# A change to a kernel

A Trainium2 kernel in raw Bass. Each change is traced through the code before it is run; then its result is given, and at the end why.

## The inputs

From the reference program:

~~~python
kernel_name = 'mk_flamingo_gated_d2_seqx_r8_fbb3c4'
~~~

The reference program's inputs, by name, type and shape:

~~~text
x: float32 [16, 128, 256]
ctx_2048: float32 [16, 128, 256]
g_xattn: float32 [2]
g_ffn: float32 [2]
L0_ffn_W_syn: float32 [1024, 256]
L0_ffn_b_syn: float32 [1024]
L0_ffn_W_out: float32 [256, 1024]
L0_ffn_b_out: float32 [256]
L0_ffn_gamma: float32 [256]
L0_ffn_beta: float32 [256]
L1_xattn_ssm_kernel: float32 [16, 256]
L1_xattn_D: float32 [16]
L1_ffn_gate_w: float32 [64, 256]
L1_ffn_w_gate_up: float32 [64, 352, 256]
L1_ffn_w_down: float32 [64, 256, 176]
L1_ffn_ws_gate_up: float32 [704, 256]
L1_ffn_ws_down: float32 [256, 352]
~~~

## The kernel

This version passes the check below. Parts that the changes do not touch are left out, as marked.

~~~python
import concourse.bass as bass
from concourse import mybir
from contextlib import ExitStack
def build(nc, x, ctxn, ctxT, ctxH, toep, gates_in, wsynT, woutT, bsyn, bout, gamma, beta, ssm_D,
          gateT, wexp, wd1, wsgu, wsd, out):
    f32, bf16, i32, u32 = mybir.dt.float32, mybir.dt.bfloat16, mybir.dt.int32, mybir.dt.uint32
    ALU = mybir.AluOpType
    ACT = mybir.ActivationFunctionType
    AX = mybir.AxisListType
    P = 128
    NT = 16
    D = 256
    N = 1024
    NH, HD = 16, 8
    NPR = HD * (HD + 1) // 2
    TOPK = 102
    ROUNDS = 5
    AIM, NEAR = TOPK - 4, TOPK - 8
    FAR = 60.0
    SIG = 13.3
    DENS = N * 0.1755
    NTD = 8
    T = NT * P
    E = 64
    K = 6
    F = 176
    F1 = F - P
    GU = 368
    CAP = 256
    ROW = 272
    CT, CE, CW = D, D + 1, D + 1 + K
    FS = [(0, P), (P, P), (2 * P, 96)]
    FSH = 352
    MAXB = 96
    NPAIR = NT // 2
    xs_rows = nc.dram_tensor("xs_rows", (E * T + P, ROW), f32, kind="Internal").ap()
    rows_v = xs_rows[0:E * T, :].rearrange("(e c) d -> e c d", c=T)
    acc = [nc.dram_tensor(f"acc{i}", (T + P, D), f32, kind="Internal").ap() for i in range(4)]
    with ExitStack() as ctx:
        def sb(name, shape, dt=f32):
            return ctx.enter_context(nc.sbuf_tensor(name, shape, dt))
        def sem(name):
            return ctx.enter_context(nc.semaphore(name))
        X = sb("X", [P, NT, D])
        Z = sb("Z", [P, NT * N])
        z = Z[:, :].rearrange("p (t n) -> p t n", n=N)
        wraw = Z[:, 0:4 * N].rearrange("p (a n) -> p a n", a=4)
        prods = Z[:, 8448:8448 + 4096].rearrange("p (a n) -> p a n", a=2)
        kv = Z[:, 12544:12544 + 4 * NT * NPR].rearrange("p (a m b r) -> p a m b r", a=2, m=2, b=NT)
        H2 = sb("H2", [P, NT, D])
        OT = H2[:, :, :].rearrange("p b (c d) -> p (b c) d", c=2).rearrange("p (l b) d -> p l b d", l=2)
# ... lines 52 to 61 left out
        ctxT_s = sb("ctxT_s", [P, 2, 2, P])
        ctxH_s = sb("ctxH_s", [P, 2, 2, NT, HD])
        toep_s = sb("toep_s", [P, 2, 2, P])
        tdiag = sb("tdiag", [P, 2, P])
# ... lines 66 to 70 left out
        bet_b = sb("bet_b", [P, D])
        D_b = sb("D_b", [P, NH])
        ident = sb("ident", [P, P])
        onesf = sb("onesf", [P, P])
        neghalf = sb("neghalf", [P, NT])
# ... lines 76 to 104 left out
        H = Z[:, 0:NT * ROW].rearrange("p (t d) -> p t d", t=NT)
# ... lines 106 to 172 left out
        psum = ctx.enter_context(nc.psum_tensor("psum", [P, 8, 512], f32))
        banks = [psum[:, i, :] for i in range(8)]
        pT, pA, pC, pY = banks[0:2], banks[2:4], banks[4:6], banks[6:8]
        r_turn, r_log = banks[0], banks[1]
# ... lines 177 to 186 left out
        tg_ready = sem("tg_ready")
        var_ready = sem("var_ready")
        rstd_ready = sem("rstd_ready")
        qn_ready = sem("qn_ready")
        sc_done = sem("sc_done")
        smax_ready = sem("smax_ready")
        attn_ready = sem("attn_ready")
        v_scaled = sem("v_scaled")
        pv_done = sem("pv_done")
        x1_done = sem("x1_done")
        hs_ready = sem("hs_ready")
        hT_full = sem("hT_full")
        hT_ready = sem("hT_ready")
        z_done = sem("z_done")
        z_ready = sem("z_ready")
        h2b_done = sem("h2b_done")
        thr_ready = sem("thr_ready")
        cnt_done = sem("cnt_done")
        masked = sem("masked")
        max_done = sem("max_done")
        bad_ready = sem("bad_ready")
        bad_done = sem("bad_done")
        hid_ready = sem("hid_ready")
        hidT_full = sem("hidT_full")
        hidT_ready = sem("hidT_ready")
        o_done = sem("o_done")
        y0_done = sem("y0_done")
        yn_ready = sem("yn_ready")
        qs_ready = sem("qs_ready")
        qT_full = sem("qT_full")
        qT_ready = sem("qT_ready")
        tdiag_ready = sem("tdiag_ready")
        kv_ready = sem("kv_ready")
        conv_done = sem("conv_done")
        prod_done = sem("prod_done")
        o3_ready = sem("o3_ready")
        o3T_done = sem("o3T_done")
        x3_done = sem("x3_done")
        out_done = sem("out_done")
        v_step = sem("v_step")
        p_step = sem("p_step")
        l_step = sem("l_step")
        gate_in = sem("gate_in")
        ws_in = sem("ws_in")
        xhid_ready = sem("xhid_ready")
        load_done = sem("load_done")
        c_done = sem("c_done")
        filled = sem("filled")
        h_ready = sem("h_ready")
        rT_full = sem("rT_full")
        rT_ready = sem("rT_ready")
        logits_done = sem("logits_done")
        negmax_ready = sem("negmax_ready")
        exp_done = sem("exp_done")
        mask_ready = sem("mask_ready")
        rank_done = sem("rank_done")
        slots_ready = sem("slots_ready")
        scattered = sem("scattered")
        sgu_done = sem("sgu_done")
        ssilu_done = sem("ssilu_done")
        shid_ready = sem("shid_ready")
        sy_done = sem("sy_done")
        base_ready = sem("base_ready")
        xT_full = sem("xT_full")
        xT_ready = sem("xT_ready")
        guA_done = sem("guA_done")
        guC_done = sem("guC_done")
        silA_done = sem("silA_done")
        silC_done = sem("silC_done")
        y_done = sem("y_done")
        y_ready = sem("y_ready")
# ... lines 258 to 286 left out
        def alone(eng, name):
            eng.sem_inc(tick[name], 1)
        block = ctx.enter_context(nc.Block())
        def bc(ap, n):
            return ap.rearrange("(a n) -> a n", a=1).to_broadcast([P, n])
        @block.sync
        def _(sp):
# ... lines 294 to 298 left out
            def load_ctx(b, par):
                sp.dma_start(ctx_s[:, par, :], ctxn[b]).then_inc(ctx_in[par], 16)
                sp.dma_start(ctxT_s[:, par], ctxT[b].rearrange("(k p) s -> p k s", p=P)).then_inc(ctx_in[par], 16)
            load_ctx(0, 0)
            load_ctx(1, 1)
            with sp.Fori(1, NT // 2) as i:
                for par in range(2):
                    b = 2 * i + par
                    sp.wait_ge(sc_done, b - 1)
                    sp.wait_ge(v_scaled, b - 1)
                    alone(sp, "sp")
                    load_ctx(b, par)
            def load_head(h, par):
                sp.dma_start(ctxH_s[:, par].rearrange("p l b i -> p (l b i)"), ctxH[h]).then_inc(head_in[par], 16)
                sp.dma_start(toep_s[:, par].rearrange("p c l -> p (c l)"), toep[h]).then_inc(head_in[par], 16)
            load_head(0, 0)
            load_head(1, 1)
            with sp.Fori(1, NH // 2) as i:
                for par in range(2):
                    h = 2 * i + par
                    sp.wait_ge(kv_ready, h - 1)
                    sp.wait_ge(conv_done, h - 1)
                    alone(sp, "sp")
                    load_head(h, par)
            sp.dma_start(gate_sb[:, :, :], gateT).then_inc(gate_in, 16)
            sp.dma_start(wsd_sb[:, 0:2, :], wsd[0:2 * P, :].rearrange("(c p) d -> p c d", p=P)).then_inc(ws_in, 16)
            sp.dma_start(wsd_sb[0:96, 2, :], wsd[2 * P:FSH, :]).then_inc(ws_in, 16)
            sp.wait_ge(o_done, NT)
            sp.dma_start(wsgu_sb, wsgu).then_inc(ws_in, 16)
            def load_weights(e, s, done):
                sp.dma_start(w_sb[:, s, :], wexp[e]).then_inc(done, 16)
                sp.dma_start(wd1_sb[:, s, :], wd1[e]).then_inc(done, 16)
            def load_rows(e, s):
                sp.dma_start(xs_sb[:, s].rearrange("p b d -> p (b d)"),
                             rows_v[e, 0:CAP, :].rearrange("(p b) d -> p (b d)", b=2)).then_inc(xs_in[s], 16)
            sp.wait_ge(o3_ready, NH)
            for s in range(4):
                load_weights(s, s, w_in[s])
            sp.wait_ge(scattered, 16 * NT * K)
            for s in range(4):
                load_rows(s, s)
            with sp.Fori(1, E // 4) as i:
                for s in range(4):
                    e = 4 * i + s
                    sp.wait_ge(tok_ready, e - 3)
                    sp.wait_ge(y_done, e - 3)
                    load_rows(e, s)
                    load_weights(e, s, w_in[s])
            sp.wait_ge(ov_ready, 1)
            sp.wait_ge(y_ready, E)
            n = sp.value_load(nov_i[0:1, 0:1], min_val=1, max_val=MAXB)
            with sp.Fori(0, n) as b:
                e = sp.value_load(eb_i[0:1, 0, bass.ds(b, 1)], min_val=0, max_val=E - 1)
                row = sp.value_load(eb_i[0:1, 1, bass.ds(b, 1)], min_val=0, max_val=E * T - P)
                sp.wait_ge(o_yr, b + 1)
                alone(sp, "sp")
                sp.dma_start(xs_sb[:, 0, 0, :], xs_rows[bass.ds(row, P), :]).then_inc(o_x, 16)
                load_weights(e, 0, o_w)
            sp.wait_ge(o_yr, n + 1)
            alone(sp, "sp")
            for q in range(2):
                for j in range(2):
                    if (q, j) == (0, 0):
                        sp.wait_ge(o_add, 16 * n)
                        alone(sp, "sp")
                    sp.wait_ge(added[q][j], 16 * (E // 2))
            for c in range(4):
                for q in range(2):
                    for j in range(2):
                        sp.dma_start(back[:, 2 * q + j, 4 * c:4 * c + 4, :],
                                     acc[2 * q + j][c * 4 * P:(c + 1) * 4 * P, :].rearrange("(t p) d -> p t d", p=P)).then_inc(back_in[c], 16)
# ... lines 370 to 374 left out
        def _(pool):
            pool.memset(ident[:, :], 0.0)
            pool.memset(onesf[:, :], 1.0)
            pool.memset(neghalf[:, :], -0.5).then_inc(p_step, 1)
            pool.wait_ge(p_step, 1)
            pool.affine_select(out=ident[:, :], in_=ident[:, :], compare_op=ALU.not_equal, fill=1.0,
                               base=0, pattern=[[-1, P]], channel_multiplier=1)
            pool.iota(iota9[:, :], pattern=[[1, 9]], base=0, channel_multiplier=0,
                      allow_small_or_imprecise_dtypes=True).then_inc(consts, 1)
            def pow_half(n):
                pool.wait_ge(var_ready, n)
                pool.tensor_tensor(rstd[:, :], mv[:, :, 1], neghalf[:, :], ALU.pow).then_inc(rstd_ready, 1)
# ... lines 387 to 419 left out
            def products(h, par, i, first):
                pool.wait_ge(head_in[par], 32 * i + 32)
                if not first:
                    pool.wait_ge(conv_done, h - 1)
                at = 0
                for d in range(HD):
                    m = pool.tensor_tensor(kv[:, par, :, :, at:at + HD - d], ctxH_s[:, par, :, :, 0:HD - d],
                                           ctxH_s[:, par, :, :, d:HD], ALU.mult)
                    at += HD - d
                m.then_inc(kv_ready, 1)
            pool.wait_ge(hid_ready, NT)
            products(0, 0, 0, True)
            products(1, 1, 0, True)
            with pool.Fori(1, NH // 2) as i:
                products(2 * i, 0, i, False)
                products(2 * i + 1, 1, i, False)
# ... lines 436 to 457 left out
            def add_rows(i, s, first):
                e, turn = 4 * i + s, 2 * i + s // 2
                pool.wait_ge(y_ready, e + 1)
                alone(pool, "pool")
                for j in range(2):
                    if not (first and s < 2):
                        pool.wait_ge(added[s % 2][j], 16 * turn)
                        alone(pool, "pool")
                    pool.indirect_dma_start(
                        out=acc[2 * (s % 2) + j][:, :], out_offset=bass.IndirectOffsetOnAxis(ap=toki[:, s, j:j + 1], axis=0),
                        in_=y_sb[:, s, j, :], in_offset=None, compute_op=ALU.add).then_inc(added[s % 2][j], 16)
# ... lines 469 to 483 left out
        def _(pe):
            pe.wait_ge(consts, 1)
            pe.wait_ge(wabs_ready, 1)
            pe.matmul(psum[:, 7, 0:2], onesf[:, :], wabs[:, :], start=True, stop=True).then_inc(wsum_done, 1)
            def scores(b, par, i, first):
                pe.wait_ge(ctx_in[par], 32 * i + 32)
                pe.wait_ge(qn_ready, b + 1)
                if not first:
                    pe.wait_ge(attn_ready, b - 1)
                for e in range(2):
                    m = pe.matmul(psum[:, par, e * D:(e + 1) * D], ctx_s[:, par, e * P:(e + 1) * P], qn[:, par, :],
                                  start=True, stop=True)
                m.then_inc(sc_done, 1)
            def mix(b, par, first):
                pe.wait_ge(attn_ready, b + 1)
                pe.wait_ge(v_scaled, b + 1)
                if not first:
                    pe.wait_ge(x1_done, b - 1)
                for e in range(2):
                    m = pe.matmul(psum[:, 2 + par, 0:D], vTs[:, par, e, :], attn[:, par, e, :], start=(e == 0), stop=(e == 1))
                m.then_inc(pv_done, 1)
            scores(0, 0, 0, True)
            scores(1, 1, 0, True)
            mix(0, 0, True)
            with pe.Fori(1, NT // 2) as i:
# ... lines 509 to 512 left out
                for e in range(2):
                    m = pe.matmul(psum[:, 3, 0:D], vTs[:, 1, e, :], attn[:, 1, e, :], start=(e == 0), stop=(e == 1))
                m.then_inc(pv_done, 1)
                scores(2 * i + 1, 1, i, False)
                mix(2 * i, 0, False)
            mix(NT - 1, 1, False)
            def turn(b, par, first):
                pe.wait_ge(hs_ready, b + 1)
                if not first:
                    pe.wait_ge(hT_ready, b - 1)
                for k in range(2):
                    m = pe.transpose(psum[:, par, k * P:(k + 1) * P], hs[:, par, k * P:(k + 1) * P], ident[:, :])
                m.then_inc(hT_full, 1)
            def expand(b, par, first):
                pe.wait_ge(hT_ready, b + 1)
                if not first:
                    pe.wait_ge(z_ready, b - 1)
                for c in range(2):
                    for k in range(2):
                        m = pe.matmul(psum[:, 2 + 2 * par + c, :], hTs[:, par, k, :], wsyn[:, k, c * 512:(c + 1) * 512],
                                      start=(k == 0), stop=(k == 1))
                m.then_inc(z_done, 1)
# ... lines 535 to 549 left out
            pe.wait_ge(bad_ready, 1)
            pe.matmul(psum[:, 0, 0:1], onesf[:, :], bad[:, :], start=True, stop=True).then_inc(bad_done, 1)
            def turn_hidden(b, par, first):
                pe.wait_ge(hid_ready, b + 1)
                if not first:
                    pe.wait_ge(hidT_ready, b - 1)
                for c in range(8):
                    m = pe.transpose(psum[:, 2 + 2 * par + c // 4, (c % 4) * P:(c % 4 + 1) * P],
                                     hidden[:, par, c * P:(c + 1) * P], ident[:, :])
                m.then_inc(hidT_full, 1)
            def project(b, par, first):
                pe.wait_ge(hidT_ready, b + 1)
                if not first:
                    pe.wait_ge(y0_done, b - 1)
                for c in range(8):
                    m = pe.matmul(psum[:, par, 0:D], hidT[:, par, c * P:(c + 1) * P], wout[:, c, :], start=(c == 0), stop=(c == 7))
                m.then_inc(o_done, 1)
            turn_hidden(0, 0, True)
            turn_hidden(1, 1, True)
            project(0, 0, True)
            turn_hidden(2, 0, False)
            project(1, 1, True)
            with pe.Fori(1, NT // 2 - 1) as i:
                turn_hidden(2 * i + 1, 1, False)
                project(2 * i, 0, False)
                turn_hidden(2 * i + 2, 0, False)
                project(2 * i + 1, 1, False)
            turn_hidden(NT - 1, 1, False)
            project(NT - 2, 0, False)
            project(NT - 1, 1, False)
            pe.wait_ge(y0_done, NT)
            def turn_q(b, par, first):
                pe.wait_ge(qs_ready, b + 1)
                if not first:
                    pe.wait_ge(qT_ready, b - 1)
                for k in range(2):
                    m = pe.transpose(psum[:, par, k * P:(k + 1) * P], hs[:, par, k * P:(k + 1) * P], ident[:, :])
                m.then_inc(qT_full, 1)
            turn_q(0, 0, True)
            turn_q(1, 1, True)
            with pe.Fori(1, NT // 2) as i:
                turn_q(2 * i, 0, False)
                turn_q(2 * i + 1, 1, False)
            pe.wait_ge(qT_ready, NT)
            def conv(h, par, first):
                pe.wait_ge(kv_ready, h + 1)
                pe.wait_ge(tdiag_ready, h + 1)
                if not first:
                    pe.wait_ge(prod_done, h - 1)
                for g in range(2):
                    r = [kv[:, par, m_, 8 * g:8 * g + 8, :].rearrange("p b r -> p (b r)") for m_ in range(2)]
                    w = 8 * NPR
                    pe.matmul(psum[:, 4 * par + g, 0:w], tdiag[:, par, :], r[0], start=True, stop=True)
                    pe.matmul(psum[:, 4 * par + 2 + g, 0:w], toep_s[:, par, 1, :], r[0], start=True, stop=False)
                    m = pe.matmul(psum[:, 4 * par + 2 + g, 0:w], tdiag[:, par, :], r[1], start=False, stop=True)
                m.then_inc(conv_done, 1)
            conv(0, 0, True)
            conv(1, 1, True)
            with pe.Fori(1, NH // 2) as i:
                conv(2 * i, 0, False)
                conv(2 * i + 1, 1, False)
            pe.wait_ge(o3_ready, NH)
            for b in range(NT):
                if b >= 4:
                    pe.wait_ge(x3_done, b - 3)
                for l in range(2):
                    m = pe.transpose(psum[:, b % 4, l * P:(l + 1) * P], OT[:, l, b, :], ident[:, :])
                m.then_inc(o3T_done, 1)
            pe.wait_ge(x3_done, NT)
            pe.wait_ge(gate_in, 16)
            def rank_tile(par, q):
                o = r_log[:, 2 * E + E * q:2 * E + E * q + E]
                pe.matmul(o, tri[:, :], mask[:, q, :], start=True, stop=False)
                if q == 1:
                    pe.matmul(o, ones[:, :], mask[:, 0, :], start=False, stop=False)
                return pe.matmul(o, ones[:, :], macc[:, par, :], start=False, stop=True)
            pe.wait_ge(ws_in, 48)
            with pe.Fori(0, NPAIR // 2) as i:
                for par in range(2):
                    u = 2 * i + par
                    pe.wait_ge(h_ready, u + 1)
                    for q in range(2):
                        for k in range(2):
                            m = pe.transpose(r_turn[:, k * CAP + q * P:k * CAP + (q + 1) * P],
                                             hst[:, par, q, k * P:(k + 1) * P], ident[:, :])
                    m.then_inc(rT_full, 1)
                    pe.wait_ge(rT_ready, u + 1)
                    for q in range(2):
                        for k in range(2):
                            m = pe.matmul(r_log[:, E * q:E * q + E], xT[:, par, k, q * P:(q + 1) * P],
                                          gate_sb[:, k, :], start=(k == 0), stop=(k == 1))
                    m.then_inc(logits_done, 1)
                    pe.wait_ge(mask_ready, u + 1)
                    rank_tile(par, 0)
                    rank_tile(par, 1).then_inc(rank_done, 1)
                    for c, (f0, fw) in enumerate(FS):
                        for g in range(2):
# ... lines 647 to 664 left out
            for v in range(3):
                m = pe.matmul(pY[0][:, v * P:(v + 1) * P], bvals[:, v, :], ident[:, :], start=True, stop=True)
            m.then_inc(brow_done, 1)
            pe.wait_ge(ov_ready, 1)
            def transposes(i, s, first):
                e, par = 4 * i + s, s % 2
                pe.wait_ge(xs_in[s], 16 * i + 16)
                if not first:
                    pe.wait_ge(xT_ready, e - 1)
                for j in range(2):
                    for k in range(2):
                        m = pe.transpose(pT[par][:, k * CAP + j * P:k * CAP + (j + 1) * P],
                                         xs_sb[:, s, j, k * P:(k + 1) * P], ident[:, :])
                m.then_inc(xT_full, 1)
            def up(i, s, first):
                e, par = 4 * i + s, s % 2
                pe.wait_ge(w_in[s], 32 * i + 32)
                pe.wait_ge(xT_ready, e + 1)
                if not first:
                    pe.wait_ge(xhid_ready, e - 1)
                for g in range(2):
# ... lines 686 to 693 left out
            def down(i, s):
                e, par = 4 * i + s, s % 2
                pe.wait_ge(xhid_ready, e + 1)
                for j in range(2):
                    pe.matmul(pY[par][:, j * D:(j + 1) * D], hid0[:, par, j * P:(j + 1) * P],
                              wd0_sb[:, s, :], start=True, stop=False)
                    m = pe.matmul(pY[par][:, j * D:(j + 1) * D], hid1[:, par, j * P:(j + 1) * P],
                                  wd1_sb[:, s, :], start=False, stop=True)
                m.then_inc(y_done, 1)
# ... lines 703 to 721 left out
            with pe.Fori(0, n) as b:
                pe.wait_ge(o_x, 16 * b + 16)
                for k in range(2):
                    m = pe.transpose(pT[0][:, k * P:(k + 1) * P], xs_sb[:, 0, 0, k * P:(k + 1) * P], ident[:, :])
                m.then_inc(o_T, 1)
                pe.wait_ge(o_w, 32 * b + 32)
# ... lines 728 to 740 left out
        def _(act):
            for dst, src, n in ((gates, gates_in, 4), (bsyn_b, bsyn, N), (bout_b, bout, D), (gam_b, gamma, D),
                                (bet_b, beta, D), (D_b, ssm_D, NH)):
                act.dma_start(dst[:, :], bc(src, n)).then_inc(small_in, 16)
            act.wait_ge(small_in, 96)
            act.activation(tg[:, :], gates[:, :], ACT.Tanh).then_inc(tg_ready, 1)
            def soft(b, par, first):
                act.wait_ge(smax_ready, b + 1)
                if not first:
                    act.wait_ge(pv_done, b - 1)
                for e in range(2):
                    m = act.activation(attn[:, par, e, :], psum[:, par, e * D:(e + 1) * D], ACT.Exp,
                                       bias=nsmax[:, par, e:e + 1], scale=1.0 / 16, accum_out=asum[:, par, e:e + 1])
                m.then_inc(attn_ready, 1)
# ... lines 755 to 759 left out
            def evac_h(b, par, first):
                act.wait_ge(hT_full, b + 1)
                if not first:
                    act.wait_ge(z_done, b - 1)
                act.activation(hTs[:, par], psum[:, par, 0:D].rearrange("p (k c) -> p k c", k=2), ACT.Copy).then_inc(hT_ready, 1)
            evac_h(0, 0, True)
            evac_h(1, 1, True)
            with act.Fori(1, NT // 2) as i:
                evac_h(2 * i, 0, False)
                evac_h(2 * i + 1, 1, False)
            act.wait_ge(z_ready, NT)
            for r in range(ROUNDS):
                act.wait_ge(thr_ready, r + 1)
                with act.Fori(NTD, NT) as t:
                    m = act.activation(ajunk[:, t - NTD, :], z[:, t, :], ACT.Sign, bias=nthr[:, bass.ds(t, 1)],
                                       accum_out=cnt[:, bass.ds(t, 1)])
                    m.then_inc(cnt_done, 1)
                act.wait_ge(cnt_done, (NT - NTD) * (r + 1))
            def evac_hidden(b, par, first):
                act.wait_ge(hidT_full, b + 1)
                if not first:
                    act.wait_ge(o_done, b - 1)
                act.activation(hidT[:, par, :].rearrange("p (a n) -> p a n", a=2), psum[:, 2 + 2 * par:4 + 2 * par, :],
                               ACT.Copy).then_inc(hidT_ready, 1)
            evac_hidden(0, 0, True)
            evac_hidden(1, 1, True)
            with act.Fori(1, NT // 2) as i:
                evac_hidden(2 * i, 0, False)
                evac_hidden(2 * i + 1, 1, False)
            act.wait_ge(yn_ready, 1)
            with act.Fori(0, NT) as t:
                act.activation(H2[:, t, :], H2[:, t, :], ACT.Identity, bias=nmr[:, bass.ds(t, 1)],
                               scale=rstd[:, bass.ds(t, 1)]).then_inc(yn_ready, 1)
            def evac_q(b, par):
                act.wait_ge(qT_full, b + 1)
                act.activation(qT[:, :, b, :], psum[:, par, 0:D].rearrange("p (k c) -> p k c", k=2), ACT.Copy).then_inc(qT_ready, 1)
            with act.Fori(0, NT // 2) as i:
                evac_q(2 * i, 0)
                evac_q(2 * i + 1, 1)
            with act.Fori(0, NPAIR // 2) as i:
                for par in range(2):
                    u = 2 * i + par
                    act.wait_ge(rT_full, u + 1)
                    act.activation(xT[:, par], r_turn[:, :].rearrange("p (k c) -> p k c", k=2), ACT.Copy).then_inc(rT_ready, 1)
                    act.wait_ge(negmax_ready, u + 1)
                    for q in range(2):
                        act.activation(e64[:, q], lg[:, q], ACT.Exp, bias=negmax[:, q:q + 1],
                                       accum_out=sum64[:, q:q + 1])
                        m = act.activation(e6[:, q], top8[:, q, 0:K], ACT.Exp, bias=negmax[:, q:q + 1])
                    m.then_inc(exp_done, 1)
                    for c, (f0, fw) in enumerate(FS):
                        act.wait_ge(sgu_done, 3 * u + c + 1)
                        act.activation(ssil[0:fw, par, c], s_up[c][0:fw, 0:CAP], ACT.Silu).then_inc(ssilu_done, 1)
            def evac(e, par, first):
                act.wait_ge(xT_full, e + 1)
                if not first:
                    act.wait_ge(guC_done, e - 1)
                act.activation(xT[:, par], pT[par][:, :].rearrange("p (k c) -> p k c", k=2), ACT.Copy).then_inc(xT_ready, 1)
            def silu(e, par, first):
                act.wait_ge(guA_done, e + 1)
                if not first:
                    act.wait_ge(xhid_ready, e - 1)
                act.activation(sil0[:, par], pA[par][:, 0:CAP], ACT.Silu).then_inc(silA_done, 1)
                act.wait_ge(guC_done, e + 1)
                act.activation(sil1[:, par], pC[par][0:F1, 0:CAP], ACT.Silu).then_inc(silC_done, 1)
            evac(0, 0, True)
            evac(1, 1, True)
            silu(0, 0, True)
            evac(2, 0, False)
            silu(1, 1, True)
            evac(3, 1, False)
            silu(2, 0, False)
            with act.Fori(1, E // 2 - 1) as i:
                evac(2 * i + 2, 0, False)
                silu(2 * i + 1, 1, False)
# ... lines 835 to 839 left out
            with act.Fori(0, n) as b:
                act.wait_ge(o_T, b + 1)
                act.activation(xT[:, 0, :, 0:P], pT[0][:, 0:CAP].rearrange("p (k c) -> p k c", k=2), ACT.Copy).then_inc(o_Tr, 1)
                act.wait_ge(o_gu, b + 1)
                act.activation(sil0[:, 0, 0:P], pA[0][:, 0:P], ACT.Silu)
                act.activation(sil1[:, 0, 0:P], pC[0][0:F1, 0:P], ACT.Silu).then_inc(o_silu, 1)
        @block.vector
        def _(dve):
            v = {"at": 0, "k": 0}
            def link(ins):
                v["k"] += 1
                ins.then_inc(v_step, 1)
                dve.wait_ge(v_step, v["at"] + v["k"])
            def loop_in(i0, per):
                v["save"] = v["at"] + v["k"]
                return v["save"]
            def tiles(lo_, hi_, per, body):
                start = v["at"] + v["k"]
                with dve.Fori(lo_, hi_) as i:
                    v["at"], v["k"] = start + (i - lo_) * per, 0
                    body(i)
                    assert v["k"] == per, (v["k"], per)
                v["at"], v["k"] = start + (hi_ - lo_) * per, 0
            def moments(src, t, signal=None):
                alone(dve, "dve")
                link(dve.bn_stats(stats[:, :], src))
                alone(dve, "dve")
                link(dve.bn_aggr(mvt[:, :], stats[:, :]))
                m = dve.tensor_copy(mv[:, t, :], mvt[:, :])
                if signal:
                    m.then_inc(signal, 1)
                else:
                    link(m)
            def variance(n):
                dve.tensor_scalar(mv[:, :, 1], mv[:, :, 1], 1e-5, None, ALU.add).then_inc(var_ready, 1)
# ... lines 875 to 877 left out
            dve.wait_ge(wraw_in, 32)
            dve.tensor_reduce(wabs[:, 0:1], wraw[:, 0:2, :], AX.XY, ALU.add, apply_absolute_value=True)
            dve.tensor_reduce(wabs[:, 1:2], wraw[:, 2:4, :], AX.XY, ALU.add, apply_absolute_value=True).then_inc(wabs_ready, 1)
            dve.wait_ge(wsum_done, 1)
            link(dve.tensor_scalar(wsc[:, :], psum[:, 7, 0:2], 1.0 / (D * N), None, ALU.mult))
            link(dve.tensor_scalar(wcut[:, :], wsc[:, :], 1e-8, 0.5, ALU.add, ALU.mult))
            link(dve.tensor_scalar(wneg[:, :], wcut[:, :], -1.0, None, ALU.mult))
# ... lines 885 to 897 left out
            def query(b, par, first):
                if not first:
                    dve.wait_ge(sc_done, b - 1)
                dve.tensor_scalar(qn[:, par, :], X[:, b, :], mv[:, b, 0:1], rstd[:, bass.ds(b, 1)], ALU.subtract, ALU.mult).then_inc(qn_ready, 1)
            def highest(b, par):
                dve.wait_ge(sc_done, b + 1)
                link(dve.tensor_reduce(smax[:, :], psum[:, par, :].rearrange("p (e d) -> p e d", e=2), AX.X, ALU.max))
                dve.tensor_scalar(nsmax[:, par, :], smax[:, :], -1.0 / 16, None, ALU.mult).then_inc(smax_ready, 1)
            def scale_v(b, par, i):
                dve.wait_ge(attn_ready, b + 1)
                dve.wait_ge(ctx_in[par], 32 * i + 32)
                link(dve.reciprocal(rsum[:, :], asum[:, par, :]))
                for e in range(2):
                    m = dve.tensor_scalar(vTs[:, par, e, :], ctxT_s[:, par, e, :], rsum[:, e:e + 1], None, ALU.mult)
                m.then_inc(v_scaled, 1)
            def add1(b, par):
                dve.wait_ge(pv_done, b + 1)
                m = dve.scalar_tensor_tensor(X[:, b, :], psum[:, 2 + par, 0:D], tg[:, 0:1], X[:, b, :], ALU.mult, ALU.add)
                m.then_inc(x1_done, 1)
                dve.wait_ge(x1_done, b + 1)
# ... lines 918 to 927 left out
            def first_pair(i):
                for par in range(2):
                    b = 2 * i + par
                    highest(b, par)
                    add1(b - 1, 1 - par)
                    moments(X[:, b - 1, :], b - 1)
                    scale_v(b, par, i)
                    query(b + 2, par, False)
# ... lines 936 to 946 left out
            def norm_h(b, par, first):
                if not first:
                    dve.wait_ge(hT_full, b - 1)
                dve.tensor_scalar(hs[:, par, :], X[:, b, :], mv[:, b, 0:1], rstd[:, bass.ds(b, 1)], ALU.subtract, ALU.mult)
                dve.tensor_scalar(H2[:, b, :], X[:, b, :], mv[:, b, 0:1], rstd[:, bass.ds(b, 1)], ALU.subtract, ALU.mult).then_inc(hs_ready, 1)
            def keep_z(b, par):
                dve.wait_ge(z_done, b + 1)
                dve.scalar_tensor_tensor(z[:, b, :].rearrange("p (a n) -> p a n", a=2), psum[:, 2 + 2 * par:4 + 2 * par, :], wsc[:, 0:1],
                                         bsyn_b[:, :].rearrange("p (a n) -> p a n", a=2), ALU.mult, ALU.add).then_inc(z_ready, 1)
            norm_h(0, 0, True)
# ... lines 957 to 959 left out
            def z_pair(i):
                norm_h(2 * i + 1, 1, False)
                keep_z(2 * i - 1, 1)
                norm_h(2 * i + 2, 0, False)
                keep_z(2 * i, 0)
# ... lines 965 to 973 left out
            def count(t, at):
                return dve.tensor_scalar(junk[:, t, :], z[:, t, :], at[:, bass.ds(t, 1)], 0.0, ALU.is_ge, ALU.add,
                                         accum_out=cnt[:, bass.ds(t, 1)])
            for r in range(ROUNDS):
                with dve.Fori(0, NTD) as t:
# ... lines 979 to 1011 left out
            with dve.Fori(NTD, NT) as t:
                dve.tensor_scalar(junk[:, t - NTD, :], z[:, t, :], hi[:, bass.ds(t, 1)], 0.0, ALU.is_ge, ALU.add,
                                  accum_out=chi[:, bass.ds(t, 1)]).then_inc(l_step, 1)
            dve.wait_ge(l_step, NTD * ROUNDS + NT - NTD)
            def keep_max(i):
                for par in range(2):
                    t = 2 * i + par
                    dve.scalar_tensor_tensor(hidden[:, par, :], z[:, t, :], hi[:, bass.ds(t, 1)], z[:, t, :],
                                             ALU.is_lt, ALU.mult).then_inc(masked, 1)
                    dve.wait_ge(masked, t + 1)
                    alone(dve, "dve")
                    m = dve.max(m8[:, par, :], hidden[:, par, :])
                    m.then_inc(max_done, 1)
                    dve.wait_ge(max_done, t + 1)
                    dve.tensor_copy(m9[:, t, 1:9], m8[:, par, :])
# ... lines 1027 to 1030 left out
            link(dve.tensor_tensor(t2[:, :], t2[:, :], t3[:, :], ALU.mult))
            link(dve.tensor_reduce(bad[:, :], t2[:, :], AX.X, ALU.min))
            link(dve.tensor_scalar(bad[:, :], bad[:, :], -1.0, 1.0, ALU.mult, ALU.add))
            dve.tensor_copy(bad[:, :], bad[:, :]).then_inc(bad_ready, 1)
            link(dve.tensor_tensor(m9s[:, :, :], iota9[:, None, :].to_broadcast([P, NT, 9]), t1[:, :, None].to_broadcast([P, NT, 9]), ALU.is_equal))
            link(dve.tensor_tensor(m9s[:, :, :], m9s[:, :, :], m9[:, :, :], ALU.mult))
            link(dve.tensor_reduce(thr[:, :], m9s[:, :, :], AX.X, ALU.add))
            dve.wait_ge(bad_done, 1)
            link(dve.tensor_copy(bad_i[:, :], psum[:, 0, 0:1]))
            n_bad = dve.value_load(bad_i[0:1, 0:1], min_val=0, max_val=P)
            with dve.If(n_bad > 0):
                with dve.Fori(0, NT) as t:
# ... lines 1043 to 1059 left out
                    dve.wait_ge(p_step, 2 + t * steps + k)
                    dve.tensor_copy(thr[:, bass.ds(t, 1)], m8[:, 0, (TOPK - 1) % 8:(TOPK - 1) % 8 + 1])
                dve.memset(t1[:, :], 0.0)
            dve.memset(t1[:, :], 0.0)
            link(dve.tensor_scalar(thr[:, :], thr[:, :], 0.0, None, ALU.max))
            def make_hidden(b, par, first):
                if not first:
                    dve.wait_ge(hidT_full, b - 1)
                dve.scalar_tensor_tensor(hidden[:, par, :], z[:, b, :], thr[:, bass.ds(b, 1)], z[:, b, :], ALU.is_ge, ALU.mult).then_inc(hid_ready, 1)
            def residual(b, par):
                dve.wait_ge(o_done, b + 1)
                dve.wait_ge(h2b_done, b + 1)
                link(dve.scalar_tensor_tensor(H2[:, b, :], psum[:, par, 0:D], wsc[:, 1:2], H2[:, b, :], ALU.mult, ALU.add))
                moments(H2[:, b, :], b, y0_done)
            make_hidden(0, 0, True)
# ... lines 1075 to 1077 left out
            def hid_pair(i):
                make_hidden(2 * i + 1, 1, False)
                residual(2 * i - 1, 1)
                make_hidden(2 * i + 2, 0, False)
                residual(2 * i, 0)
            tiles(1, NT // 2 - 1, 6, hid_pair)
            make_hidden(NT - 1, 1, False)
            residual(NT - 3, 1)
            residual(NT - 2, 0)
            residual(NT - 1, 1)
            dve.wait_ge(y0_done, NT)
            variance(3)
            dve.wait_ge(rstd_ready, 3)
            dve.scalar_tensor_tensor(nmr[:, :], mv[:, :, 0], -1.0, rstd[:, :], ALU.mult, ALU.mult).then_inc(yn_ready, 1)
            def add2(t):
                dve.wait_ge(yn_ready, t + 2)
                link(dve.tensor_tensor(H2[:, t, :], H2[:, t, :], gam_b[:, :], ALU.mult))
                link(dve.tensor_tensor(X[:, t, :], X[:, t, :], H2[:, t, :], ALU.add))
                moments(X[:, t, :], t)
            tiles(0, NT, 5, add2)
            variance(4)
            dve.wait_ge(rstd_ready, 4)
            def query3(b, par, first):
                if not first:
                    dve.wait_ge(qT_full, b - 1)
                dve.tensor_scalar(hs[:, par, :], X[:, b, :], mv[:, b, 0:1], rstd[:, bass.ds(b, 1)], ALU.subtract, ALU.mult).then_inc(qs_ready, 1)
            query3(0, 0, True)
            query3(1, 1, True)
            def q_pair(i):
                query3(2 * i, 0, False)
                query3(2 * i + 1, 1, False)
            tiles(1, NT // 2, 0, q_pair)
            def diag(h, par, i, first):
                dve.wait_ge(head_in[par], 32 * i + 32)
                if not first:
                    dve.wait_ge(conv_done, h - 1)
                dve.scalar_tensor_tensor(tdiag[:, par, :], ident[:, :], D_b[:, bass.ds(h, 1)], toep_s[:, par, 0, :], ALU.mult, ALU.add).then_inc(tdiag_ready, 1)
            def times_q(h, par):
                dve.wait_ge(conv_done, h + 1)
                R = prods[:, par, :].rearrange("p (g b j s) -> p g b j s", g=4, b=8, j=HD)
                Y = psum[:, 4 * par:4 * par + 4, 0:8 * NPR].rearrange("p g (b r) -> p g b r", r=NPR)
                at = 0
                for d in range(HD):
                    n = HD - d
                    y = Y[:, :, :, at:at + n]
                    q0 = qT[:, :, :, bass.ds(h * HD, n)].rearrange("p l (g b) i -> p (l g) b i", g=2)
                    m = dve.tensor_tensor(R[:, :, :, d:HD, d], y, q0, ALU.mult)
                    if d:
                        q1 = qT[:, :, :, bass.ds(h * HD + d, n)].rearrange("p l (g b) i -> p (l g) b i", g=2)
                        m = dve.tensor_tensor(R[:, :, :, 0:n, HD - d], y, q1, ALU.mult)
                    at += n
                m.then_inc(prod_done, 1)
                dve.wait_ge(prod_done, h + 1)
                dve.tensor_reduce(OT[:, :, :, bass.ds(h * HD, HD)].rearrange("p l b j -> p (l b) j"),
                                  prods[:, par, :].rearrange("p (r j s) -> p r j s", j=HD, s=HD), AX.X, ALU.add).then_inc(o3_ready, 1)
            dve.wait_ge(qT_ready, NT)
            diag(0, 0, 0, True)
            diag(1, 1, 0, True)
            times_q(0, 0)
            with dve.Fori(1, NH // 2) as i:
                diag(2 * i, 0, i, False)
                times_q(2 * i - 1, 1)
                diag(2 * i + 1, 1, i, False)
                times_q(2 * i, 0)
            times_q(NH - 1, 1)
            for b in range(NT):
                dve.wait_ge(o3T_done, b + 1)
                dve.scalar_tensor_tensor(X[:, b, :], psum[:, b % 4, 0:D], tg[:, 2:3], X[:, b, :], ALU.mult, ALU.add).then_inc(x3_done, 1)
                dve.wait_ge(x3_done, b + 1)
                moments(X[:, b, :], b)
            variance(5)
            dve.wait_ge(rstd_ready, 5)
            dve.wait_ge(c_done, 2)
            R = 22
            def normalise(u, par):
                for q in range(2):
                    dve.tensor_scalar(hst[:, par, q, :], X[:, 2 * u + q, :], mv[:, 2 * u + q, 0:1], rstd[:, bass.ds(2 * u + q, 1)], ALU.subtract, ALU.mult)
                    m = dve.tensor_scalar(H[:, 2 * u + q, 0:D], X[:, 2 * u + q, :], mv[:, 2 * u + q, 0:1], rstd[:, bass.ds(2 * u + q, 1)], ALU.subtract, ALU.mult)
                m.then_inc(h_ready, 1)
            def route(u, par):
                dve.wait_ge(logits_done, u + 1)
                link(dve.tensor_copy(lg[:, :, :], r_log[:, 0:2 * E].rearrange("p (q e) -> p q e", q=2)))
                alone(dve, "dve")
                dve.max(top8[:, 0, :], lg[:, 0, :])
                link(dve.max(top8[:, 1, :], lg[:, 1, :]))
                dve.tensor_scalar(negmax[:, :], top8[:, :, 0], -1.0, None, ALU.mult).then_inc(negmax_ready, 1)
                dve.max_index(idx8[:, 0, :], top8[:, 0, :], lg[:, 0, :])
                link(dve.max_index(idx8[:, 1, :], top8[:, 1, :], lg[:, 1, :]))
                link(dve.tensor_copy(idxf[:, :, :], idx8[:, :, :]))
                for q in range(2):
                    dve.tensor_copy(H[:, 2 * u + q, CE:CE + K], idxf[:, q, 0:K])
                for q in range(2):
                    m = dve.tensor_tensor(oh[:, q], iota_e[:, None, :].to_broadcast([P, K, E]),
                                      idxf[:, q, 0:K, None].to_broadcast([P, K, E]), ALU.is_equal)
                link(m)
                dve.tensor_reduce(mask[:, :, :], oh[:, :, :, :].rearrange("p q k e -> p q e k"), AX.X, ALU.max).then_inc(mask_ready, 1)
                dve.wait_ge(exp_done, u + 1)
                link(dve.tensor_reduce(den[:, :, 0], e6[:, :, :], AX.X, ALU.add))
                link(dve.scalar_tensor_tensor(den[:, :, 1], sum64[:, :], 1e-20, den[:, :, 0], ALU.mult, ALU.add))
                link(dve.reciprocal(den[:, :, 0], den[:, :, 1]))
# ... lines 1178 to 1186 left out
                link(m)
                link(dve.tensor_reduce(slotf[:, :, :], prod[:, :, :, :], AX.X, ALU.add))
                for q in range(2):
                    m = dve.tensor_copy(slot[:, 2 * u + q, :], slotf[:, q, :])
                m.then_inc(slots_ready, 1)
            def shared_hidden(u, par):
                for c, (f0, fw) in enumerate(FS):
                    dve.wait_ge(ssilu_done, 3 * u + c + 1)
                    dve.tensor_tensor(shid[0:fw, par, c], ssil[0:fw, par, c], s_up[c][0:fw, CAP:2 * CAP], ALU.mult).then_inc(shid_ready, 1)
            def shared_out(u, par):
                dve.wait_ge(sy_done, u + 1)
                for j in range(2):
                    m = dve.scalar_tensor_tensor(X[:, 2 * u + j, :], s_y[par][:, j * D:(j + 1) * D], tg[:, 3:4], X[:, 2 * u + j, :], ALU.mult, ALU.add)
                m.then_inc(base_ready, 1)
            def route_pair(i, last):
                for par in range(2):
                    u = 2 * i + par
                    route(u, par)
                    shared_hidden(u, par)
                    if not (last and par):
                        normalise(u + 1, 1 - par)
                    shared_out(u, par)
# ... lines 1209 to 1228 left out
            for r, c in enumerate((6, 7, 1)):
                m = dve.tensor_scalar(bvals[:, r, :], ident[:, :], 0.0, ov_s[:, c:c + 1], ALU.mult, ALU.add)
            m.then_inc(bval_ready, 1)
            dve.wait_ge(brow_done, 1)
# ... lines 1233 to 1243 left out
            with dve.Fori(0, n) as b:
                dve.tensor_copy(gcol[:, :], gidx[:, bass.ds(b, 1)]).then_inc(gcol_ready, 1)
                dve.wait_ge(padded, 16 * b + 16)
                alone(dve, "dve")
            def weights(i, s, first):
                e, par, turn = 4 * i + s, s % 2, 2 * i + s // 2
                dve.wait_ge(xs_in[s], 16 * i + 16)
                if not first:
                    dve.wait_ge(added[par][0], 16 * turn - 16)
                    dve.wait_ge(added[par][1], 16 * turn - 16)
                for j in range(2):
                    dve.scalar_tensor_tensor(wsel[:, s, j, :], xs_sb[:, s, j, CE:CE + K], iota_e[:, bass.ds(e, 1)],
                                             xs_sb[:, s, j, CW:CW + K], ALU.is_equal, ALU.mult, accum_out=wtok[:, s, j:j + 1])
                dve.tensor_copy(toki[:, s, :], xs_sb[:, s, :, CT]).then_inc(tok_ready, 1)
            def expert_hidden(e, par, first):
                if not first:
                    dve.wait_ge(y_done, e - 1)
                dve.wait_ge(silA_done, e + 1)
                dve.tensor_tensor(hid0[:, par], sil0[:, par], pA[par][:, CAP:2 * CAP], ALU.mult)
                dve.wait_ge(silC_done, e + 1)
                dve.tensor_tensor(hid1[:, par], sil1[:, par], pC[par][64:64 + F1, 0:CAP], ALU.mult).then_inc(xhid_ready, 1)
            def weigh(e, s):
                par = s % 2
                dve.wait_ge(tok_ready, e + 1)
                dve.wait_ge(y_done, e + 1)
                for j in range(2):
                    m = dve.tensor_scalar(y_sb[:, s, j, :], pY[par][:, j * D:(j + 1) * D], wtok[:, s, j:j + 1], None, ALU.mult)
                m.then_inc(y_ready, 1)
# ... lines 1272 to 1290 left out
            with dve.Fori(0, n) as b:
                dve.tensor_copy(ovcol[:, 0:1], rows_f[:, 2, bass.ds(b, 1)]).then_inc(o_col, 1)
                dve.wait_ge(o_x, 16 * b + 16)
                dve.wait_ge(o_col, b + 1)
# ... lines 1295 to 1314 left out
def kernel(**inputs):
# ... lines 1316 to 1318 left out
    def toeplitz(k):
        p = np.concatenate([np.zeros((16, 128), k.dtype), k], 1)
        i = np.arange(128)[None, None, :] - np.arange(128)[None, :, None]
        return np.stack([p[:, 128 + i[0]], p[:, 256 + i[0]]], 2).reshape(16, 128, 256)
    def expert_weights(w, down):
        w = w.reshape(64, 352, 2, 128).transpose(0, 3, 2, 1)
        o = np.zeros((64, 128, 2, 368), w.dtype)
        o[..., 0:128] = w[..., 0:128]
        o[..., 128:256] = w[..., 176:304]
        o[..., 256:304] = w[..., 128:176]
        o[..., 320:368] = w[..., 304:352]
        return np.concatenate([o.reshape(64, 128, 736), down[:, 0:128]], 2)
# ... lines 1331 to 1355 left out
    args = [nc.dram_tensor(n, v.shape, mybir.dt.from_np(v.dtype), kind="ExternalInput").ap() for n, v in arrays.items()]
    args.append(nc.dram_tensor("out_0", (16, 128, 256), mybir.dt.float32, kind="ExternalOutput").ap())
# ... lines 1358 to 1361 left out
~~~

## The check

Each version is built for the chip and then run in the instruction-level simulator with its race detector on. The run must end, and the outputs must be finite and agree with the reference within bounds. A version can fail by a data race, a semaphore race, a deadlock, NaN or inf, wrong values, a read of memory that it has not written, or a refusal by the build. The simulator fills memory that was never written with NaN and refuses most reads of bytes that still belong to an earlier tile.

## Change 1, to the kernel above

~~~diff
--- before.py
+++ after.py
@@ -13,6 +13,7 @@
     N = 1024
     NH, HD = 16, 8
     NPR = HD * (HD + 1) // 2
+    OS = 320
     TOPK = 102
     ROUNDS = 5
     AIM, NEAR = TOPK - 4, TOPK - 8
@@ -219,6 +220,8 @@
         kv_ready = sem("kv_ready")
         conv_done = sem("conv_done")
         prod_done = sem("prod_done")
+        halves_ready = sem("halves_ready")
+        osum_done = sem("osum_done")
         o3_ready = sem("o3_ready")
         o3T_done = sem("o3T_done")
         x3_done = sem("x3_done")
@@ -603,11 +606,23 @@
                     pe.matmul(psum[:, 4 * par + 2 + g, 0:w], toep_s[:, par, 1, :], r[0], start=True, stop=False)
                     m = pe.matmul(psum[:, 4 * par + 2 + g, 0:w], tdiag[:, par, :], r[1], start=False, stop=True)
                 m.then_inc(conv_done, 1)
+            def sum_queries(h, par):
+                pe.wait_ge(halves_ready, h + 1)
+                for l in range(2):
+                    for s in range(HD // 2):
+                        m = pe.matmul(psum[:, 4 * par + l, OS:OS + P], ident[:, :],
+                                      prods[:, par, l * 1024:(l + 1) * 1024].rearrange("p (r s) -> p r s", s=HD)[:, :, s],
+                                      start=(s == 0), stop=(s == HD // 2 - 1))
+                m.then_inc(osum_done, 1)
             conv(0, 0, True)
             conv(1, 1, True)
             with pe.Fori(1, NH // 2) as i:
+                sum_queries(2 * i - 2, 0)
                 conv(2 * i, 0, False)
+                sum_queries(2 * i - 1, 1)
                 conv(2 * i + 1, 1, False)
+            sum_queries(NH - 2, 0)
+            sum_queries(NH - 1, 1)
             pe.wait_ge(o3_ready, NH)
             for b in range(NT):
                 if b >= 4:
@@ -796,6 +811,15 @@
             with act.Fori(0, NT // 2) as i:
                 evac_q(2 * i, 0)
                 evac_q(2 * i + 1, 1)
+            def keep_sums(h, par):
+                act.wait_ge(osum_done, h + 1)
+                for l in range(2):
+                    m = act.activation(OT[:, l, :, bass.ds(h * HD, HD)],
+                                       psum[:, 4 * par + l, OS:OS + P].rearrange("p (b j) -> p b j", j=HD), ACT.Copy)
+                m.then_inc(o3_ready, 1)
+            with act.Fori(0, NH // 2) as i:
+                keep_sums(2 * i, 0)
+                keep_sums(2 * i + 1, 1)
             with act.Fori(0, NPAIR // 2) as i:
                 for par in range(2):
                     u = 2 * i + par
@@ -1112,8 +1136,10 @@
                 if not first:
                     dve.wait_ge(conv_done, h - 1)
                 dve.scalar_tensor_tensor(tdiag[:, par, :], ident[:, :], D_b[:, bass.ds(h, 1)], toep_s[:, par, 0, :], ALU.mult, ALU.add).then_inc(tdiag_ready, 1)
-            def times_q(h, par):
+            def times_q(h, par, first=False):
                 dve.wait_ge(conv_done, h + 1)
+                if not first:
+                    dve.wait_ge(o3_ready, h - 1)
                 R = prods[:, par, :].rearrange("p (g b j s) -> p g b j s", g=4, b=8, j=HD)
                 Y = psum[:, 4 * par:4 * par + 4, 0:8 * NPR].rearrange("p g (b r) -> p g b r", r=NPR)
                 at = 0
@@ -1128,13 +1154,17 @@
                     at += n
                 m.then_inc(prod_done, 1)
                 dve.wait_ge(prod_done, h + 1)
-                dve.tensor_reduce(OT[:, :, :, bass.ds(h * HD, HD)].rearrange("p l b j -> p (l b) j"),
-                                  prods[:, par, :].rearrange("p (r j s) -> p r j s", j=HD, s=HD), AX.X, ALU.add).then_inc(o3_ready, 1)
+                halves = prods[:, par, :].rearrange("p (r s) -> p r s", s=HD)
+                dve.tensor_tensor(halves[:, :, 0:HD // 2], halves[:, :, 0:HD // 2], halves[:, :, HD // 2:HD], ALU.add).then_inc(halves_ready, 1)
             dve.wait_ge(qT_ready, NT)
             diag(0, 0, 0, True)
             diag(1, 1, 0, True)
-            times_q(0, 0)
-            with dve.Fori(1, NH // 2) as i:
+            times_q(0, 0, True)
+            diag(2, 0, 1, False)
+            times_q(1, 1, True)
+            diag(3, 1, 1, False)
+            times_q(2, 0)
+            with dve.Fori(2, NH // 2) as i:
                 diag(2 * i, 0, i, False)
                 times_q(2 * i - 1, 1)
                 diag(2 * i + 1, 1, i, False)
~~~

### Trace

1. The diff, hunk by hunk.
   - Constant `OS = 320`, a column offset inside a PSUM bank.
   - Two new semaphores, `halves_ready` and `osum_done`.
   - PE: `sum_queries(h, par)` reads `prods[:, par]` and writes `psum[:, 4*par+l, 320:448]` for l = 0, 1. It is placed before each `conv` in the loop and twice after it.
   - ACT: `keep_sums` reads those PSUM columns, writes `OT`, and increments `o3_ready`.
   - DVE: `times_q` gains a wait on `o3_ready`. Its reduce becomes an in-place add of halves with `halves_ready`. Iteration i=1 of the loop is unrolled by hand.

2. `OS = 320`: does it overlap the conv results? `w = 8 * NPR` = 8*36 = 288, so conv uses columns 0:288. The sums use 320:448, below 512. The bytes are disjoint, but the banks are the same: 0, 1 for par 0 and 4, 5 for par 1.

3. Is the arithmetic right? `prods[:, par]` has 2048 elements, viewed as g=4, b=8, j=8, s=8. The `halves` view has r=256, s=8, and the add leaves s and s+4 summed in s = 0..3. `sum_queries` takes l*1024 onwards, r=128 (16 b by 8 j), column s with step 8. Four matmuls with `ident` as stationary give the sum over s = 0..3. With g = (l, half), 1024 elements are one l, and r runs over (b j). `keep_sums` splits 128 as "(b j)" into `OT[:, l, :, h*8:h*8+8]`, shape [P, 16, 8]. The values match the old reduce.

4. Is every element of `prods` written? The s=d products cover j = d..7, and the s=8-d products cover j = 0..7-d. For s=3 this gives j 3..7, and from d=5 j 0..2. All 64 pairs per block are filled. `dve.wait_ge(prod_done, h + 1)` precedes the in-place add, so its inputs have landed. The add is elementwise on identical output and first-input positions, and the second input is disjoint.

5. Accumulation bits. The first matmul of each l has `start=(s == 0)`, which clears the whole bank's bits, by the Trainium skill's page on PSUM. Could it break an open conv group? PE runs in order, the conv groups in those banks have closed with `stop=True`, and l=0 and l=1 use different banks. A later conv's `start=True` clears bits but not the data in columns 320:448. This closes for the values.

6. Operand legality. ACT may read fp32 PSUM and write SBUF. PE reads SBUF and writes 128 fp32 columns in one bank. DVE's add is SBUF only. Nothing here is barred.

7. Reuse of `prods`. `times_q(2)` overwrites par 0, which `sum_queries(0)` reads. `dve.wait_ge(o3_ready, h - 1)` is o3_ready >= 1, incremented by `keep_sums(0)`, which waited `osum_done` >= 1 after the last matmul of `sum_queries(0)`. Closed, and likewise for h=3 with o3_ready >= 2. The first two calls have no earlier reader.

8. Reuse of columns 320:448. `sum_queries(2)` waits `halves_ready` >= 3, which follows `times_q(2)`, which waited o3_ready >= 1. So ACT has read the sums of h=0 by then. Closed by the same wait.

9. Deadlock, first trips. PE runs conv(0), conv(1), then sum_queries(0), needing halves 1 from times_q(0). conv(2) needs `tdiag_ready` >= 3, from `diag(2, 0, 1, False)`, which sits after times_q(0) and waits conv_done >= 1. `sum_queries(1)` needs times_q(1), with no o3 wait. conv(3) needs diag(3), which waits conv_done >= 2. times_q(2) needs conv_done >= 3 and o3_ready >= 1. A middle trip, i=4: diag(8) waits conv_done 7, times_q(7) waits conv_done 8 and o3_ready 6, and PE reaches sum_queries(6) after conv(7). At the end sum_queries(14) and (15) follow, giving o3_ready 16 for the NH waits. The unrolled DVE order matches the old i=1 trip exactly. No cycle.

10. PSUM reads and writes by bank around `keep_sums`. The PE loop has `sum_queries(2 * i - 2, 0)` followed at once by `conv(2 * i, 0, False)`. For i=1, sum_queries(0) fills bank 0 and bank 1 columns 320:448 and raises `osum_done` to 1. ACT then reads bank 0, then bank 1. Meanwhile conv(2) writes bank 0 (`4 * par + g`, g=0) and then bank 1. What holds conv(2) back until ACT finishes? Its waits are `kv_ready` >= 3, `tdiag_ready` >= 3 and `prod_done` >= 1.
    - `prod_done` is from times_q(0), before the sums.
    - `tdiag_ready` 3 is from diag(2), issued on DVE before any o3_ready wait. It waits `head_in` and `conv_done` >= 1.
    - `kv_ready` 3 is from Pool's products(2), which waits `head_in` and `conv_done` >= 1. `head_in` comes from SP, waiting only on `kv_ready` and `conv_done`.
    None reaches `o3_ready` >= 1 or any ACT increment after `osum_done`.

11. Does a later trip gain the order? For i=4, conv(8) needs o3_ready >= 7 to be clear of `keep_sums(6)`. diag(8) follows times_q(6), whose wait is o3_ready >= 5, so it covers keep_sums(4) only. kv_ready 9 depends on conv_done 7. The pair stays unordered. For par 1, conv(9) follows sum_queries(7) against keep_sums(7) in banks 4 and 5, with the same gap. The last loop trip, conv(14) against keep_sums(12), has it too.

12. Do disjoint columns excuse it? The Trainium skill's page on PSUM says a TensorE write and a ScalarE read in one bank and quadrant collide even at disjoint columns, and asks for a semaphore guard by bank. Both accesses span all 128 partitions, so every quadrant is shared. That is a bank conflict between PE and ACT.

13. The other bank neighbours. DVE's Y reads of banks 4*par..4*par+3 by times_q(h) end before `halves_ready`, so they are clear of sum_queries(h). times_q(h+2) reads the banks after o3_ready >= h+1, so it is clear of keep_sums(h). The later transposes into banks 0..3 wait `o3_ready` NH. Only conv lacks the guard.

14. `OT` shares `H2`. The last DVE use of H2 in add2 is linked, and ACT reaches keep_sums only through later DVE increments. The SP weight loads wait o3_ready NH, by which time the prods reads are done. No second fault.

15. Forecast: values, deadlock and buffer reuse hold. The fault is conv(h+2) writing banks 4*par and 4*par+1 while keep_sums(h) may still read them, with no wait between. It first becomes possible at conv(2) against keep_sums(0), and recurs for each head. The remaining doubt is whether the detector judges by bank or by bytes; the check names a bank conflict as a race.

Verdict before the run: it fails with a data race (chance of passing: 17 in 100).

### Result

The version failed with a data race.

~~~text
PsumBankConflict: PSUM bank conflict (core 0): Activation READ(psum) and the earlier PE WRITE(psum) both use PSUM bank 0, partitions 0-31, and nothing orders them: the earlier instruction is PE instruction #471 and engine Activation is only synchronized with PE instructions through #470.
Prior Instruction I-1269 :  PE Matmult wait:S[prod_done]>=R[PE_tmp_1253] out=[dt.float32@psum_set:[[4096, 128], [1, 288]]] in=[dt.float32@Z_set+12544:[[16384, 128], [1, 288]], dt.float32@tdiag_set:[[256, 128], [1, 128]]] start_tensor_calc=True stop_tensor_calc=True tile_size=(128, 128) tile_position=(0, 0) 
Current Instruction I-2007 : ACT Activation out=[dt.float32@H2_set:R[Activation_tmp_2005][[4096, 128], [128, 16], [1, 8]]] in=[dt.float32@psum_set+320:[[4096, 128], [1, 128]], 0, 1, 0] func=ActivationFunctionType.Copy 
~~~

## Trying a fix

Step 10 found this fault. PE #471 (I-1269), which waits on `prod_done` and writes 288 columns of bank 0, is the first matmul of `conv(2)`. I-2007 is the `keep_sums(0)` read at column 320. Activation is ordered only through #470, the end of `sum_queries(0)`.

~~~diff
--- before.py
+++ after.py
@@ -600,4 +600,5 @@
                 if not first:
                     pe.wait_ge(prod_done, h - 1)
+                    pe.wait_ge(o3_ready, h - 1)
                 for g in range(2):
                     r = [kv[:, par, m_, 8 * g:8 * g + 8, :].rearrange("p b r -> p (b r)") for m_ in range(2)]
~~~

Each later `conv(h)` now waits until `keep_sums(h - 2)` has finished both reads, so both parities and every trip are covered. No cycle arises: PE issues `sum_queries(h - 2)` before `conv(h)`, and that `keep_sums` needs nothing later. At h=2 and h=3 the counts are 1 and 2. The remaining risk is a conflict in left-out lines that the first error hid; the printed bank users are ordered. Chance of passing: 92 in 100.

The patched version passed the check.

The pass confirms `pe.wait_ge(o3_ready, h - 1)` in this simulator; the patched version was not run on a chip. It cures the fault by real order. The message names no head: 0 and 2 are read from the code. Given up is the overlap of a later `conv` with `keep_sums` two heads before, its matmuls into banks `4 * par + 2 + g` included. The pass tests neither wait alone, but `prod_done` is now implied.

## Why change 1 failed

The deciding rule is in the message: two engines both use one PSUM bank and the same quadrant of partitions, and nothing orders them. By the Trainium skill's page on PSUM, a TensorE write and a ScalarE read of one bank and quadrant at once raise `PSUM_COLLISION` and can return wrong data, at disjoint columns too. A chip is exposed to harm (not run).

Before the change, DVE's products were the only reads of the conv banks in this loop, and they ended before `prod_done`. The old reduce read `prods` in SBUF, so `pe.wait_ge(prod_done, h - 1)` covered each reader of the bank.

The trace in hindsight. Step 10 decided it, by following each of conv(2)'s waits back to its source. Step 12 supplied the bank rule, and step 11 recounts correctly: conv(8) needs `o3_ready` 7, while DVE's order gives only 5. One clause of step 15 is false: the printed check names a data race but does not name a bank conflict, so that support for the forecast was missing until the message came. Its words "recurs for each head" hold only for h = 0 to 13, since no `conv` follows `keep_sums(14)` or `keep_sums(15)`. The result settles step 15's open doubt: the detector judges by bank and partitions, since it objected to columns 0:288 against 320:448. The patched version passed with the order that steps 10 and 11 found missing, and no second fault showed.

To carry over. When a change puts a new result in spare columns of a PSUM bank and another engine reads it, check that the next access to that bank in the same quadrants by an engine other than the reader's, at any column, is ordered after that reader, directly or through other waits, and not only after the old one.
